# A change to a kernel

A Trainium2 kernel in raw Bass. Each change is traced through the code before it is run; then its result is given, and at the end why.

## The inputs

From the reference program:

~~~python
kernel_name = 'mk_conv_attn_hybrid_d2_conv_nchw128_r4_a0959e'
~~~

The reference program's inputs, by name, type and shape:

~~~text
x: float32 [32, 32, 16, 25]
L0_conv_A_learned: float32 [25, 25]
L0_conv_A_flat: float32 [25, 25]
L0_conv_A_intra: float32 [25, 25]
L0_conv_A_inter: float32 [25, 25]
L0_conv_Wgc: float32 [32, 32]
L0_conv_bn_gc: float32 [4, 32]
L0_conv_Wb1: float32 [8, 32]
L0_conv_bn_b1: float32 [4, 8]
L0_conv_Wt1: float32 [8, 8, 5]
L0_conv_bn_t1: float32 [4, 8]
L0_conv_Wb2: float32 [8, 32]
L0_conv_bn_b2: float32 [4, 8]
L0_conv_Wt2: float32 [8, 8, 5]
L0_conv_bn_t2: float32 [4, 8]
L0_conv_Wb3: float32 [8, 32]
L0_conv_bn_b3: float32 [4, 8]
L0_conv_bn_p3: float32 [4, 8]
L0_conv_Wb4: float32 [8, 32]
L0_conv_bn_b4: float32 [4, 8]
L1_attn_rotation_params: float32 [1024]
L1_attn_entangle_params: float32 [1024]
L1_attn_Wq: float32 [32, 32]
L1_attn_Wk: float32 [32, 32]
L1_attn_Wv: float32 [32, 32]
L1_ffn_W: float32 [32, 32]
L1_ffn_V: float32 [32, 32]
L1_ffn_gamma: float32 [32]
L1_ffn_beta: float32 [32]
~~~

## The kernel

This version passes the check below. Parts that the changes do not touch are left out, as marked.

~~~python
from contextlib import ExitStack
import numpy as np
import concourse.bass as bass
from concourse import mybir
F32 = mybir.dt.float32
BF16 = mybir.dt.bfloat16
I32 = mybir.dt.int32
ALU = mybir.AluOpType
ACT = mybir.ActivationFunctionType
B, C, T, V = 32, 32, 16, 25
N = T * V
NB = 4
G = B // NB
PAIRS = G // 2
P = NB * C
BR, CB, K = 4, C // 4, 5
CH = C // 2
TT, MT = 4, 100
OUTER = (-2, -1, 1, 2)
PAD = 4 * V
BN_EPS = LN_EPS = 1e-5
L = 10
NC = N // L
UNROLL = 5
# ... lines 25 to 33 stand in the diff
    for name, width in entries:
# ... lines 35 to 46 stand in the diff
        def sb(name, shape, dt=F32):
            return ctx.enter_context(nc.sbuf_tensor(name, shape, dt))
        def sem(name):
            return ctx.enter_context(nc.semaphore(name))
        cst = sb("cst", [P, ALL_W])
        def c_(name, rows=P):
# ... lines 53 to 62 stand in the diff
        wsc = sb("wsc", [P, P])
        diag = sb("diag", [P, P])
        flag = sb("flag", [1, 1], I32)
        ps = ctx.enter_context(nc.psum_tensor("ps", [P, 8, 512], F32))
        sq = [sb(f"sq{h}", [P, N])[:, :] for h in range(2)]
# ... lines 68 to 77 stand in the diff
            cut[0] += width
            return a if dt == F32 else a.bitcast(dt)
        xks = piece(2 * TT * P).rearrange("p (g n) -> p g n", g=2)
        xk = [xks[:, h, :] for h in range(2)]
        y0 = [piece(N) for _ in range(2)]
        y4 = [piece(N) for _ in range(2)]
# ... lines 84 to 91 stand in the diff
                  for _ in range(2))
        rk = [piece(N) for _ in range(2)]
        rq = [piece(N) for _ in range(2)]
# ... lines 95 to 117 stand in the diff
        def col(n, w=1, rows=P):
            return small[0:rows, n:n + w]
        rowsum, dmax, dln, dcol = (col(n, 1, MT) for n in range(4))
        bn_ln, bn_r, bn_s, bn_ms, bn_h = (col(4 + 3 * n, 3) for n in range(5))
        bn_s2, bn_h2 = col(19, 3), col(22, 3)
        mv, mm, tot, m2, vv, lnv, rsv, scl, msc, shf, okc = (
# ... lines 124 to 131 stand in the diff
        zeroed, abs_done, dve_c, act_c, pe_c, prep_done = (
            sem(n) for n in ("zeroed", "abs_done", "dve_c", "act_c", "pe_c", "prep_done"))
        (v_mixed, y0_ready, mixed, y_ready, branched, zp_ready, mx_ready, u_ready, u_act, pooled, tapped, ts_ready,
         t0_ready) = (
# ... lines 136 to 145 stand in the diff
                             "pv_done", "rden_ready", "nrm_ready", "t1_ready"))
        centered2, sq2_ready, var2_done, ln2_ready, rs2_ready, xl2_ready, wx_done, stat_ready = (
            sem(n) for n in ("centered2", "sq2_ready", "var2_done", "ln2_ready", "rs2_ready", "xl2_ready",
                             "wx_done", "stat_ready"))
        bn_c, bn_pe, bn_act, wsc_ready, start_ok, cmp_c, cmp_pe, flag_ok, added = (
            sem(n) for n in ("bn_c", "bn_pe", "bn_act", "wsc_ready", "start_ok", "cmp_c", "cmp_pe", "flag_ok",
                             "added"))
        pre = [sem("pre0"), sem("pre1")]
        y_ok = [sem("y_ok0"), sem("y_ok1")]
        CREDIT = 2
        CREDIT1 = 1
        CREDIT_DMA = 16
# ... lines 158 to 163 stand in the diff
            return tap_in[par][j][C * k:C * k + C, :], zp[par][C * j:C * j + C, o:o + N]
        def at(t, g):
            return t[:, bass.ds(g, 1), :].rearrange("p o n -> p (o n)")
        block = ctx.enter_context(nc.Block())
        @block.sync
        def _(sp):
# ... lines 170 to 179 stand in the diff
                    kpp, qpp = kp[par], qp[par]
                    for scratch, lo, hi, part in (
                            (dka, 0, 2, kpp[:, 0:1].to_broadcast([P, 2, N])),
                            (dka, 2, 4, kpp[:, 1:2].to_broadcast([P, 2, N])),
                            (dqa, 0, 2, qpp[:, 1:3]), (dqa, 2, 4, qpp[:, 1:3]),
                            (dkb, 0, 2, kpp[:, 0:3:2]),
                            (dqb, 0, 2, qpp[:, 0:2])):
                        sp.dma_start(scratch[bass.ds(g, 1), :, N * lo:N * hi].rearrange("o p (s n) -> (o p) s n", n=N),
# ... lines 188 to 221 stand in the diff
                    sp.dma_start(out[g:g + OUT_G].rearrange("g p n -> p g n"),
                                 outs[:, g:g + OUT_G, :]).then_inc(out_done, 16)
                sp.wait_ge(out_done, 16 * (G // OUT_G) * sums)
            store_output(1)
            sp.wait_ge(flag_ok, 1)
            with sp.If(sp.value_load(flag[0:1, 0:1], min_val=0, max_val=1) != 0):
                store_output(2)
# ... lines 229 to 235 stand in the diff
                nc.gpsimd.memset(t, v).then_inc(zeroed, 1)
            pool.wait_ge(zeroed, len(fills))
            pool.wait_ge(early_in, 16)
            with pool.Fori(0, PAIRS) as i:
                a, b, f = (ep[:, s, :] for s in range(3))
                pool.wait_ge(es_ready, 2 * i + 2 + CREDIT)
                pool.wait_ge(e_stored, 16 * i + CREDIT_DMA)
                nc.gpsimd.tensor_tensor(a, es, c_("not_first").to_broadcast([P, N]), ALU.mult).then_inc(e_step, 1)
                pool.wait_ge(e_step, 3 * i + 1)
                nc.gpsimd.tensor_tensor(es, es, a, ALU.add).then_inc(e_step, 1)
                pool.wait_ge(e_step, 3 * i + 2)
                nc.gpsimd.tensor_tensor(b, es, c_("third").to_broadcast([P, N]), ALU.mult).then_inc(e_step, 1)
                pool.wait_ge(e_step, 3 * i + 3)
                nc.gpsimd.tensor_tensor(f, es, b, ALU.add).then_inc(e_ready, 1)
            def values(g, par):
                nc.gpsimd.tensor_copy(vb[:, par, :], at(vst, g)).then_inc(vb_ready, 1)
            def residual(g):
# ... lines 253 to 258 stand in the diff
                for par in range(2):
                    residual(2 * i + par)
                    values(2 * i + 2 + par, par)
            residual(G - 2)
        @block.scalar
        def _(act):
            act.dma_start(cst[:, 0:LATE_W], consts[:, 0:LATE_W]).then_inc(late_in, 16)
            nc.scalar.preload_act_table_set("natural_log_exp_and_others")
            act.wait_ge(early_in, 16)
            nc.scalar.activation(dd, c_("al", MT), ACT.Abs, accum_out=rowsum)
            nc.scalar.activation(t2, c_("alT", MT), ACT.Abs).then_inc(abs_done, 1)
            nc.scalar.activation(bn_ln, c_("bn_v"), ACT.Ln, bias=c_("eps")).then_inc(act_c, 1)
            act.wait_ge(act_c, 1)
            nc.scalar.activation(bn_r, bn_ln, ACT.Exp, scale=-0.5).then_inc(act_c, 1)
# ... lines 273 to 275 left out
            nc.scalar.activation(dcol, dln, ACT.Exp, scale=-0.5).then_inc(act_c, 1)
# ... lines 277 to 282 left out
            def branches(i):
                for par in range(2):
                    act.wait_ge(branched, 2 * i + par + 1)
                    for lo, hi, f in ((0, 96, ACT.Relu), (96, P, ACT.Identity)):
                        last = nc.scalar.activation(zp[par][lo:hi, PAD:PAD + N], ps[lo:hi, 2 * par, 0:N], f,
                                                    bias=bn_h2[lo:hi, S_Z:S_Z + 1], scale=bn_s2[lo:hi, S_Z:S_Z + 1])
                    last.then_inc(zp_ready, 1)
                for par in range(2):
                    act.wait_ge(zp_ready, 2 * i + par + 1)
                    for k in ACT_TAPS:
                        last = nc.scalar.copy(*tap_input(par, 1, k))
# ... lines 294 to 300 left out
            def squares(i):
# ... lines 302 to 304 left out
            def inverse_roots(i):
                for par in range(2):
                    act.wait_ge(var_done, 2 * i + par + 1)
                    nc.scalar.activation(rstd[par], ps[:, 5 + 2 * par, 0:N], ACT.Ln,
                                         bias=c_("eps")).then_inc(ln_ready, 1)
                for par in range(2):
                    act.wait_ge(ln_ready, 2 * i + par + 1)
                    nc.scalar.activation(rstd[par], rstd[par], ACT.Exp, scale=-0.5).then_inc(rstd_ready, 1)
            def kq_firsts(i):
                for par in range(2):
                    g = 2 * i + par
                    act.wait_ge(kq_done, g + 1)
                    act.wait_ge(kq_stored[par], 96 * i + CREDIT_DMA)
                    for parts, slot, s, n, ready in ((kp, K_AT[0], sqk, 4, k1_ready), (qp, Q_AT[0], sqq, 5, q1_ready)):
                        nc.scalar.copy(parts[par][:, slot, :], ps[:, n + 2 * par, 0:N])
                        nc.scalar.activation(s[par], ps[:, n + 2 * par, 0:N], ACT.Square).then_inc(ready, 1)
            def v_and_squares(i):
# ... lines 322 to 328 stand in the diff
                    nc.scalar.copy(es[lo:hi], ps[lo:hi, 5 + 2 * par, 0:N]).then_inc(es_ready, 1)
            y_relu(0)
            branches(0)
            t_relu(0)
            with act.Fori(0, PAIRS - 1) as i:
                squares(i)
                y_relu(i + 1)
                inverse_roots(i)
                branches(i + 1)
                kq_firsts(i)
# ... lines 339 to 351 stand in the diff
                    act.wait_ge(centered2, g + 1)
                    nc.scalar.activation(sq2, ps[:, 6, 0:N], ACT.Square).then_inc(sq2_ready, 1)
                elif step == 1:
                    act.wait_ge(var2_done, g + 1)
                    nc.scalar.activation(rs2, ps[:, 7, 0:N], ACT.Ln, bias=c_("eps")).then_inc(ln2_ready, 1)
                else:
                    act.wait_ge(ln2_ready, g + 1)
                    nc.scalar.activation(rs2, rs2, ACT.Exp, scale=-0.5).then_inc(rs2_ready, 1)
            def weights(g, par):
# ... lines 361 to 380 stand in the diff
                    if u:
                        outer(0, 0, u - 1)
            weights(1, 1)
# ... lines 384 to 390 stand in the diff
            for step in range(3):
                norm2(G - 1, step)
            act.wait_ge(bn_c, 4)
            nc.scalar.activation(lnv, vv, ACT.Ln, bias=c_("eps")).then_inc(bn_act, 1)
            act.wait_ge(bn_act, 1)
            nc.scalar.activation(rsv, lnv, ACT.Exp, scale=-0.5).then_inc(bn_act, 1)
# ... lines 397 to 399 left out
            def steps(base, count):
                with act.Fori(0, count // UNROLL) as i:
                    for k, bank in enumerate(BANKS):
                        s = UNROLL * i + k
                        for h in range(2):
                            act.wait_ge(pre[h], base + s + 1)
                            nc.scalar.activation(
                                yb[:, bass.ds(s + 1, 1), 4 * h:4 * h + 4, :].rearrange("p o g c -> p (o g c)"),
                                ps[:, 4 * h + bank, 0:HALF], ACT.Sigmoid, bias=shf).then_inc(y_ok[h], 1)
# ... lines 409 to 415 left out
        def _(dve):
# ... lines 417 to 421 left out
            dve.wait_ge(early_in, 16)
# ... lines 423 to 433 left out
            link(nc.vector.scalar_tensor_tensor(out=ia, in0=ps[0:MT, 2, 0:MT], scalar=dcol,
                                                in1=c_("ident", MT)[:, 0:MT], op0=ALU.mult, op1=ALU.add))
            dve.wait_ge(pe_c, 3)
            nc.vector.tensor_copy(mlo[:, 0, :], ps[0:MT, 2, 0:MT])
            link(nc.vector.tensor_copy(t2, ps[0:MT, 3, 0:MT]))
            dve.wait_ge(pe_c, 6)
# ... lines 440 to 446 stand in the diff
                    nc.vector.tensor_copy(y0[par], ps[:, 2 * par, 0:N]).then_inc(y0_ready, 1)
            def tap_inputs(i):
                for par in range(2):
# ... lines 450 to 454 left out
                    for j in range(2):
                        for k in range(len(OUTER)):
                            if j == 0 or k not in ACT_TAPS:
                                last = nc.vector.tensor_copy(*tap_input(par, j, k))
                        last.then_inc(u_ready, 1)
# ... lines 460 to 462 left out
            def add_x(i):
                for par in range(2):
                    dve.wait_ge(tapped, 2 * i + par + 1)
                    nc.vector.scalar_tensor_tensor(out=ts[par], in0=ps[:, 2 * par + 1, 0:N],
                                                   scalar=bn_s2[:, S_POST:S_POST + 1], in1=at(t0, 2 * i + par),
                                                   op0=ALU.mult, op1=ALU.add).then_inc(ts_ready, 1)
            def norm(i):
                for par in range(2):
                    g = 2 * i + par
                    dve.wait_ge(rstd_ready, g + 1)
                    nc.vector.tensor_tensor(xl[par], ps[:, 4 + 2 * par, 0:N], rstd[par],
                                            ALU.mult).then_inc(xl_ready, 1)
            def rests(i):
                for par in range(2):
# ... lines 477 to 481 left out
                    nc.vector.tensor_tensor(rq[par], ps[:, 5 + 2 * par, 0:N], qp[par][:, Q_AT[0], :],
                                            ALU.subtract).then_inc(rq_ready, 1)
            def parts(i):
                for par in range(2):
                    g = 2 * i + par
                    for n, (r, p, slots) in enumerate(((rk, kp, K_AT), (rq, qp, Q_AT))):
                        dve.wait_ge((rk_ready, rq_ready)[n], g + 1)
                        nc.vector.tensor_copy(p[par][:, slots[1], :], r[par]).then_inc(seconds, 1)
                    for n, (r, p, slots) in enumerate(((rk, kp, K_AT), (rq, qp, Q_AT))):
# ... lines 491 to 496 stand in the diff
            add_x(0)
            with dve.Fori(0, PAIRS - 1) as i:
                y_copy(i + 1)
                norm(i)
                tap_inputs(i + 1)
# ... lines 502 to 525 stand in the diff
            def quotient(g, first=False):
                dve.wait_ge(pv_done, g + 1)
                dve.wait_ge(rden_ready, g + 1)
                if not first:
                    dve.wait_ge(t1_ready, g)
# ... lines 531 to 537 stand in the diff
                dve.wait_ge(wx_done, g + 1)
                nc.vector.bn_stats(at(stat, g), ps[:, 7, 0:N]).then_inc(stat_ready, 1)
# ... lines 540 to 547 stand in the diff
                        reciprocals(g - 1, first=not norms)
                    if products and u == 4:
                        quotient(g - 1, first=not norms)
                    if norms and u == 3:
                        norm2(g - 2)
            dve.wait_ge(e_done, G)
            attend(0, 0, False, False)
            attend(1, 1, True, False)
# ... lines 556 to 563 stand in the diff
            nc.vector.tensor_tensor(t0[:, G - 1, :], t0[:, G - 1, :], nrm, ALU.add).then_inc(t1_ready, 1)
            norm2(G - 1)
# ... lines 566 to 577 left out
            nc.vector.tensor_tensor(m2, tot[:, 0:1], tot[:, 0:1], ALU.mult).then_inc(cmp_c, 1)
# ... lines 579 to 581 left out
            blink(nc.vector.tensor_tensor(scl, rsv, c_("gamma"), ALU.mult))
            blink(nc.vector.tensor_scalar(diag[:, :], c_("ident"), scl, None, ALU.mult))
            blink(nc.vector.tensor_tensor(msc, tot[:, 0:1], scl, ALU.mult))
            blink(nc.vector.tensor_tensor(shf, c_("beta"), msc, ALU.subtract))
            nc.vector.memset(yb[:, 0, :, :], 0.0).then_inc(start_ok, 1)
# ... lines 587 to 596 left out
            def add_residual():
                with dve.Fori(0, L // UNROLL) as i:
                    for k in range(UNROLL):
                        j = UNROLL * i + k
                        for h in range(2):
                            dve.wait_ge(y_ok[h], L + j + 1 + CREDIT)
                        nc.vector.tensor_tensor(by_step(outs, j), by_step(t0, j),
                                                yb[:, bass.ds(j + 1, 1), :, :].rearrange("p o g c -> p (o g c)"),
                                                ALU.add).then_inc(added, 1)
            add_residual()
            dve.wait_ge(cmp_c, 3)
            nc.vector.tensor_tensor(yd, yb[:, L, :, :], ys, ALU.subtract).then_inc(cmp_c, 1)
            dve.wait_ge(cmp_c, 4)
            nc.vector.tensor_tensor(ys, yd, yd, ALU.mult).then_inc(cmp_c, 1)
            dve.wait_ge(cmp_c, 5)
            nc.vector.tensor_scalar(yd, ys, MEET, None, ALU.is_le, ALU.add, accum_out=okc).then_inc(cmp_c, 1)
# ... lines 613 to 616 left out
            with dve.If(dve.value_load(flag[0:1, 0:1], min_val=0, max_val=1) != 0):
                with dve.Fori(0, NC - 1) as k:
                    chain(2 * L + L * k)
                for h in range(2):
                    dve.wait_ge(y_ok[h], 2 * L + L * (NC - 1) + CREDIT)
                dve.wait_ge(out_done, 16 * (G // OUT_G))
                add_residual()
# ... lines 624 to 630 stand in the diff
            pe.wait_ge(dve_c, 2)
            mm_(ps[0:MT, 2, 0:MT], t2, dd, start=True, stop=True).then_inc(pe_c, 1)
            pe.wait_ge(dve_c, 9)
            mm_(ps[0:MT, 2, 0:MT], c_("intraT", MT), ia, start=True, stop=True).then_inc(pe_c, 1)
            mm_(ps[0:MT, 3, 0:MT], c_("interT", MT), ia, start=True, stop=True).then_inc(pe_c, 1)
            pe.wait_ge(dve_c, 10)
            mm_(ps[0:MT, 0, 0:MT], c_("flatT", MT), t2, start=True, stop=True).then_inc(pe_c, 1)
            pe.wait_ge(late_in, 16)
            mm_(ps[:, 6, 0:P], c_("rotT"), c_("wqT"), start=True, stop=True).then_inc(pe_c, 1)
            mm_(ps[:, 7, 0:P], c_("entT"), c_("wkT"), start=True, stop=True).then_inc(pe_c, 1)
            pe.wait_ge(prep_done, 1)
            def mix_v(i):
                pe.wait_ge(x_tok_in, 16 * i + 16)
                for par in range(2):
                    if not isinstance(i, int):
                        pe.wait_ge(zp_ready, 2 * i + par - 1)
                    for tt in range(TT):
                        for h in range(2):
                            o = P * tt + NB * CH * h
                            last = mm_(ps[NB * CH * h:NB * CH * (h + 1), 2 * par, MT * tt:MT * tt + MT],
                                       xk[par][0:MT, o:o + NB * CH], mlo[:, h, :], start=True, stop=True,
                                       skip_group_check=True)
                    last.then_inc(v_mixed, 1)
            def mix_c(i):
                for par in range(2):
# ... lines 656 to 658 left out
                    mm_(ps[:, 2 * par + 1, 0:N], c_("mix"), y0[par], start=True, stop=True).then_inc(mixed, 1)
            def branches(i):
                for par in range(2):
                    pe.wait_ge(y_ready, 2 * i + par + 1)
                    mm_(ps[:, 2 * par, 0:N], c_("branch"), y4[par], start=True, stop=True).then_inc(branched, 1)
            def taps(i):
                for par in range(2):
# ... lines 666 to 673 left out
                    mm_(ps[:, 2 * par + 1, 0:N], c_("middle"), zp[par][:, PAD:PAD + N],
                        start=False, stop=True).then_inc(tapped, 1)
            def center(i):
                for par in range(2):
# ... lines 678 to 683 stand in the diff
                    g = 2 * i + par
                    pe.wait_ge(sq_ready, g + 1)
                    pe.wait_ge(es_ready, g + 1)
                    mm_(ps[:, 5 + 2 * par, 0:N], c_("mean"), sq[par], start=True, stop=True).then_inc(var_done, 1)
            def project_kq(i):
                for par in range(2):
                    pe.wait_ge(xl_ready, 2 * i + par + 1)
                    mm_(ps[:, 4 + 2 * par, 0:N], aq[:, 1, :], xl[par], start=True, stop=True)
                    mm_(ps[:, 5 + 2 * par, 0:N], aq[:, 0, :], xl[par], start=True, stop=True).then_inc(kq_done, 1)
            def project_v(i):
# ... lines 694 to 702 stand in the diff
                        o = 2 * C * par + C * n
                        last = mm_(ps[o:o + C, 5 + 2 * par, 0:N], c_("sel"), s[par], start=True, stop=True,
                                   skip_group_check=True)
                    last.then_inc(e_done, 1)
# ... lines 707 to 710 left out
            with pe.Fori(0, PAIRS - 1) as i:
                mix_v(i + 1)
                center(i)
                mix_c(i + 1)
                variance(i)
                branches(i + 1)
# ... lines 717 to 753 stand in the diff
                mm_(ps[:, 6, 0:N], c_("center"), at(t0, g), start=True, stop=True).then_inc(centered2, 1)
            def variance2(g):
                pe.wait_ge(sq2_ready, g + 1)
                pe.wait_ge(stat_ready, g + 1)
# ... lines 758 to 799 stand in the diff
            variance2(G - 1)
            wx(G - 1)
            pe.wait_ge(bn_c, 3)
            mm_(ps[:, 5, 0:2], c_("avg4"), mm, start=True, stop=True).then_inc(bn_pe, 1)
            pe.wait_ge(bn_c, 6)
            mm_(ps[:, 6, 0:P], c_("w"), diag[:, :], start=True, stop=True).then_inc(bn_pe, 1)
            pe.wait_ge(wsc_ready, 1)
            def steps(base, sweep, count):
                with pe.Fori(0, count // UNROLL) as i:
                    for k, bank in enumerate(BANKS):
# ... lines 810 to 812 left out
                        for h in range(2):
                            pe.wait_ge(y_ok[h], base + s + 1)
# ... lines 815 to 817 left out
                        for h in range(2):
                            pe.wait_ge(y_ok[h], base + s + CREDIT)
# ... lines 820 to 830 left out
def _blocks(a, n):
    r, c = a.shape
    m = np.zeros((n * r, n * c), a.dtype)
    for k in range(n):
        m[k * r:k * r + r, k * c:k * c + c] = a
    return m
def _constants(i):
    f = np.float32
    m = np.zeros((P, ALL_W), f)
    def put(name, a):
        o, w = COLUMNS[name]
        a = np.asarray(a)
        assert a.shape[1] == w, name
        m[0:a.shape[0], o:o + w] = a
# ... lines 845 to 850 left out
    for j, name in enumerate(("bn_b1", "bn_b2", "bn_b3", "bn_b4")):
        bn[:, C * j:C * j + C, 1] = np.tile(i["L0_conv_" + name], (1, NB))
# ... lines 853 to 861 left out
    r = np.arange(P)[:, None] % RB
    put("not_first", np.where(np.isin(r, (1, 2)), -1, 0).astype(f))
    put("third", np.where(r == 2, -1, 0).astype(f))
    put("gamma", np.tile(i["L1_ffn_gamma"], NB)[:, None])
# ... lines 866 to 871 stand in the diff
    middle = np.zeros((BR, NB, CB, NB, BR, CB), f)
    for b in range(NB):
        mix[:, b, :, b] = i["L0_conv_Wgc"].T.reshape(2, CH, C)
# ... lines 875 to 887 left out
    mean = np.full((C, C), 1 / C, f)
# ... lines 889 to 899 left out
    put("avg4", np.tile(np.eye(C, dtype=f) / NB, (NB, NB)))
# ... lines 901 to 915 left out
~~~

## The check

Each version is built for the chip and then run in the instruction-level simulator with its race detector on. The run must end, and the outputs must be finite and agree with the reference within bounds. A version can fail by a data race, a semaphore race, a deadlock, NaN or inf, wrong values, a read of memory that it has not written, or a refusal by the build. The simulator fills memory that was never written with NaN and refuses most reads of bytes that still belong to an earlier tile. The race detector takes semaphore waits and drains, with what follows from them, as order. Queue order serves between TensorE's matmuls and transposes, except in the row-tile case below; on another engine it does not order a compute instruction's write after an earlier compute instruction's read, whatever the distance. It also counts as data races, when nothing orders them, two engines on one PSUM bank and 32-partition quadrant, reads included; two matmuls from different row tiles of one tiling mode into one bank and quadrant; and two Pool instructions in which different Q7 cores both read or both write the same 16 partitions, the cores being counted from each operand's start partition. A wait on an engine's compute instruction covers its earlier compute instructions. Most reads of SBUF or PSUM bytes last written under another tensor's name are refused, padding included.

## Change 1, to the kernel above

~~~diff
--- before.py
+++ after.py
@@ -25,9 +25,15 @@
 BANKS = (0, 1, 2, 3, 1)
 COLS = G * NC
 HALF = COLS // 2
-PROB = NB * TT * N
+FULL = N // P
+TAIL = N - FULL * P
+TILES = NB * FULL + 1
+UNITS = (TILES + 1) // 2
+ADDS = NB * (FULL - 1)
+PROB = TILES * N
 RB = 8
 TWO_ONES = float(np.frombuffer(np.uint32(0x3F803F80).tobytes(), np.float32)[0])
+ARENA = 12600
 MEET = (2.0 ** -18) ** 2
 COLUMNS = {}
 def _place(at, *entries):
@@ -35,12 +41,13 @@
         COLUMNS[name] = (at, width)
         at += width
     return at
-MIX_AT = _place(0, ("center", P), ("mean", P), ("wT", P), ("w", P), ("vT", P), ("avg4", P))
+MIX_AT = _place(0, ("center", P), ("mean", P), ("wT", P), ("w", P), ("vT", P), ("avg4", P), ("tail_ones", P))
 LATE_W = _place(MIX_AT, ("mix", P), ("branch", P), ("taps", 2 * P), ("middle", P), ("rotT", P), ("wqT", P),
                 ("entT", P), ("wkT", P), ("wvT", P), ("sel", C))
 KEEP_AT = _place(LATE_W, ("al", MT), ("alT", MT), ("intraT", MT), ("interT", MT), ("flatT", MT))
 ALL_W = _place(KEEP_AT, ("ident", P), ("bn_g", 3), ("bn_b", 3), ("bn_m", 3), ("bn_v", 3), ("keep", 3), ("pass", 3),
-               ("not_first", 1), ("third", 1), ("gamma", 1), ("beta", 1), ("eps", 1), ("ones", C))
+               ("not_first", 1), ("third", 1), ("gamma", 1), ("beta", 1), ("eps", 1), ("in_tail", 1),
+               ("ones", C))
 assert KEEP_AT - MIX_AT >= NB * N
 def build(nc, x_tok, x, consts, out):
     with ExitStack() as ctx:
@@ -53,10 +60,14 @@
             o, w = COLUMNS[name]
             return cst[0:rows, o:o + w]
         t0 = sb("t0", [P, G, N])
-        vst = sb("vst", [MT, G, 4 * P])
-        stacks = sb("stacks", [P, 4 * B * N // 2])
-        arena = sb("arena", [P, 2 * PROB + N])
-        vb = sb("vb", [MT, 2, 4 * P])
+        vst = sb("vst", [P, G, 4 * P])
+        ka, kb, qa, qb = ([sb(f"{name}{h}", [P, NB, N], BF16) for h in range(2)] for name in ("ka", "kb", "qa", "qb"))
+        xl2 = sb("xl2", [P, G, N])
+        yb = sb("yb", [P, L + 1, G, NC])
+        ys, yd = (sb(name, [P, G, NC])[:, :, :] for name in ("ys", "yd"))
+        outs = sb("outs", [P, G, N])
+        arena = sb("arena", [P, ARENA])
+        vb = sb("vb", [P, 2, 4 * P])
         prep = sb("prep", [P, 2 * P + 5 * MT])
         small = sb("small", [P, 64])
         stat = sb("stat", [P, G, 6])
@@ -68,10 +79,6 @@
         aq = prep[:, 0:2 * P].rearrange("p (k n) -> p k n", k=2)
         mlo = prep[0:MT, 2 * P:2 * P + 2 * MT].rearrange("p (k n) -> p k n", k=2)
         t2, ia, dd = (prep[0:MT, 2 * P + n * MT:2 * P + n * MT + MT] for n in (2, 3, 4))
-        def stack(n):
-            w = B * N // 2
-            return stacks[:, n * w:(n + 1) * w].bitcast(BF16).rearrange("p (b n) -> p b n", n=N)
-        ka, kb, qa, qb = (stack(n) for n in range(4))
         cut = [0]
         def piece(width, dt=F32):
             a = arena[:, cut[0]:cut[0] + width]
@@ -84,8 +91,8 @@
         zp = [piece(N + 2 * PAD) for _ in range(2)]
         tap_in = [[piece(N) for _ in range(2)] for _ in range(2)]
         mx, ts = y0, y4
-        assert cut[0] <= PROB
-        cut[0] = PROB
+        at_1 = max(cut[0], PROB)
+        cut[0] = at_1
         rstd = [piece(N) for _ in range(2)]
         xl = [piece(N) for _ in range(2)]
         kp, qp = ([piece(3 * N // 2, BF16).rearrange("p (s n) -> p s n", n=N) for _ in range(2)]
@@ -95,23 +102,12 @@
         es = piece(N)
         ep = piece(3 * N // 2, BF16).rearrange("p (s n) -> p s n", n=N)
         sqk, sqq = sq, rstd
-        assert cut[0] <= 2 * PROB + N
-        prob = [arena[0:MT, h * PROB:(h + 1) * PROB].rearrange("p (b k n) -> p b k n", b=NB, k=TT)
-                for h in range(2)]
-        rden = arena[:, 2 * PROB:2 * PROB + N]
-        psum = cst[0:MT, MIX_AT:MIX_AT + NB * N].rearrange("p (b n) -> p b n", b=NB)
+        assert max(cut[0], at_1 + PROB + N) <= ARENA
+        prob = [arena[:, o:o + PROB].rearrange("p (k n) -> p k n", k=TILES) for o in (0, at_1)]
+        rden = arena[:, at_1 + PROB:at_1 + PROB + N]
+        psum = cst[:, MIX_AT:MIX_AT + NB * N].rearrange("p (b n) -> p b n", b=NB)
         nrm, sq2 = sq
         rs2 = prep[:, 0:N]
-        xl2 = stacks[:, 0:G * 2 * N].rearrange("p (g n) -> p g n", g=G)
-        def xs(g):
-            return xl2[:, bass.ds(g, 1), 0:N].rearrange("p o n -> p (o n)")
-        at_y = B * N // 2
-        yb = stacks[:, at_y:at_y + (L + 1) * COLS].rearrange("p (s g c) -> p s g c", s=L + 1, g=G)
-        at_y += (L + 1) * COLS
-        ys, yd = (stacks[:, at_y + n * COLS:at_y + (n + 1) * COLS].rearrange("p (g c) -> p g c", g=G)
-                  for n in range(2))
-        at_y += 2 * COLS
-        outs = stacks[:, at_y:at_y + G * N].rearrange("p (g n) -> p g n", n=N)
         dka, dqa, dkb, dqb = (nc.dram_tensor(name, [G, P, n * N], BF16, kind="Internal").ap()
                               for name, n in (("dka", 4), ("dqa", 4), ("dkb", 2), ("dqb", 2)))
         de = nc.dram_tensor("de", [PAIRS, P, N], BF16, kind="Internal").ap()
@@ -124,8 +120,8 @@
             col(25, 2), col(27, 2), col(29, 2), *(col(n) for n in range(31, 39)))
         S_GC, S_Z, S_POST = 0, 1, 2
         K_AT, Q_AT = (0, 1, 2), (1, 2, 0)
-        early_in, late_in, x_tok_in, x_in, one_rows, e_rows_in, e_stored, out_done = (
-            sem(n) for n in ("early_in", "late_in", "x_tok_in", "x_in", "one_rows", "e_rows_in",
+        early_in, late_in, x_tok_in, x_in, one_rows, e_stored, out_done = (
+            sem(n) for n in ("early_in", "late_in", "x_tok_in", "x_in", "one_rows",
                              "e_stored", "out_done"))
         kq_stored = [sem("kq_stored0"), sem("kq_stored1")]
         stack_in = [sem("stack_in0"), sem("stack_in1")]
@@ -136,10 +132,10 @@
             sem(n) for n in ("v_mixed", "y0_ready", "mixed", "y_ready", "branched", "zp_ready", "mx_ready",
                              "u_ready", "u_act", "pooled", "tapped", "ts_ready", "t0_ready"))
         (centered, sq_ready, var_done, ln_ready, rstd_ready, xl_ready, kq_done, k1_ready, q1_ready, rk_ready,
-         rq_ready, seconds, parts_ready, v_done, v_ready, e_done, es_ready, e_step, e_ready) = (
+         rq_ready, seconds, parts_ready, v_done, v_ready, tail_ready, e_done, es_ready, e_step, e_ready) = (
             sem(n) for n in ("centered", "sq_ready", "var_done", "ln_ready", "rstd_ready", "xl_ready", "kq_done",
                              "k1_ready", "q1_ready", "rk_ready", "rq_ready", "seconds", "parts_ready", "v_done",
-                             "v_ready", "e_done", "es_ready", "e_step", "e_ready"))
+                             "v_ready", "tail_ready", "e_done", "es_ready", "e_step", "e_ready"))
         (s_done, e1_done, p_ready, part_sum, psum_ready, sums_done, vb_ready, pv_done, rden_ready, nrm_ready,
          t1_ready) = (
             sem(n) for n in ("s_done", "e1_done", "p_ready", "part_sum", "psum_ready", "sums_done", "vb_ready",
@@ -158,6 +154,10 @@
         OUT_G = 2
         def by_step(t, s):
             return t[:, :, :].rearrange("p g (c s) -> p s (g c)", s=L)[:, bass.ds(s, 1), :].rearrange("p o n -> p (o n)")
+        def tiles(u):
+            return 2 * u, min(2 * u + 2, TILES)
+        def slot(par, u):
+            return (par * UNITS + u) % 2
         ACT_TAPS = (2, 3)
         def tap_input(par, j, k):
             o = PAD + V * OUTER[k] * (j + 1)
@@ -170,10 +170,7 @@
             sp.dma_start(cst[:, LATE_W:], consts[:, LATE_W:]).then_inc(early_in, 16)
             def load_tokens(i):
                 sp.dma_start(xks[0:MT], x_tok[2 * i:2 * i + 2].rearrange("g p n -> p g n")).then_inc(x_tok_in, 16)
-            def block_in(dst, first, rows, src, g, done):
-                sp.dma_start(dst[first:first + rows, bass.ds(NB * g, NB), :], src).then_inc(done, 16)
-            def stack(i):
-                later = not isinstance(i, int) or i > 0
+            def store(i):
                 for par in range(2):
                     g = 2 * i + par
                     sp.wait_ge(parts_ready, 2 * g + 2)
@@ -188,34 +185,36 @@
                                      part).then_inc(kq_stored[par], 16)
                 sp.wait_ge(e_ready, i + 1 + CREDIT1)
                 sp.dma_start(de[bass.ds(i, 1)].rearrange("o p n -> p (o n)"), ep[:, 2, :]).then_inc(e_stored, 16)
-                for par in range(2):
-                    g = 2 * i + par
-                    if later:
-                        sp.wait_ge(stack_in[par], 16 * 4 * i)
-                    sp.wait_ge(kq_stored[par], 96 * i + 96 + CREDIT_DMA)
-                    for dst, scratch, n in ((ka, dka, 4), (qa, dqa, 4), (kb, dkb, 2), (qb, dqb, 2)):
-                        block_in(dst, 0, n * C, scratch[bass.ds(g, 1)].rearrange(
-                            "o (b c) (s n) -> (c s) (o b) n", b=NB, n=N), g, stack_in[par])
-                if later:
-                    sp.wait_ge(e_rows_in, 16 * 4 * i)
+            def load_operands(i, par):
+                g = 2 * i + par
+                sp.wait_ge(kq_stored[par], 96 * i + 96 + CREDIT_DMA)
                 sp.wait_ge(e_stored, 16 * i + 16 + CREDIT_DMA)
+                for dst, scratch, n in ((ka, dka, 4), (qa, dqa, 4), (kb, dkb, 2), (qb, dqb, 2)):
+                    sp.dma_start(dst[par][0:n * C, :, :], scratch[bass.ds(g, 1)].rearrange(
+                        "o (b c) (s n) -> (c s) (o b) n", b=NB, n=N)).then_inc(stack_in[par], 16)
                 rows = de[bass.ds(i, 1)].rearrange("o (g h b r) n -> g h r (o b) n", g=2, h=2, b=NB)
-                for par in range(2):
-                    block_in(kb, 2 * C, 3, rows[par, 0, 0:3], 2 * i + par, e_rows_in)
-                    block_in(qb, 2 * C + 3, 3, rows[par, 1, 0:3], 2 * i + par, e_rows_in)
+                for h, (dst, row) in enumerate(((kb, 2 * C), (qb, 2 * C + 3))):
+                    sp.dma_start(dst[par][row:row + 3, :, :], rows[par, h, 0:3]).then_inc(stack_in[par], 16)
             load_tokens(0)
             sp.dma_start(t0[:, :, :], x.rearrange("g p n -> p g n")).then_inc(x_in, 16)
             for s in (*kq_stored, e_stored):
                 sp.sem_inc(s, CREDIT_DMA)
-            sp.wait_ge(zeroed, 6)
-            sp.dma_start(kb[67:70, :, :], qb[64:67, :, :]).then_inc(one_rows, 16)
+            sp.wait_ge(zeroed, 8)
+            for h in range(2):
+                sp.dma_start(kb[h][67:70, :, :], qb[h][64:67, :, :]).then_inc(one_rows, 16)
+            sp.wait_ge(one_rows, 32)
             for i in range(PAIRS - 1):
                 sp.wait_ge(v_mixed, 2 * i + 2)
                 load_tokens(i + 1)
-                if i >= 2:
-                    stack(i - 2)
-            with sp.Fori(PAIRS - 3, PAIRS) as i:
-                stack(i)
+            store(0)
+            for par in range(2):
+                load_operands(0, par)
+            with sp.Fori(1, PAIRS) as i:
+                store(i)
+            with sp.Fori(1, PAIRS) as i:
+                for par in range(2):
+                    sp.wait_ge(s_done, UNITS * (2 * i + par - 1))
+                    load_operands(i, par)
             def store_output(sums):
                 sp.wait_ge(added, L * sums)
                 for g in range(0, G, OUT_G):
@@ -229,7 +228,9 @@
         @block.gpsimd
         def _(pool):
             fills = [(zp[h][:, o:o + PAD], 0.0) for h in range(2) for o in (0, PAD + N)]
-            fills += [(t[64:96, :, :].rearrange("p b n -> p (b n)").bitcast(F32), v) for t, v in ((kb, 0.0), (qb, TWO_ONES))]
+            fills += [(t[h][64:96, :, :].rearrange("p b n -> p (b n)").bitcast(F32), v)
+                      for t, v in ((kb, 0.0), (qb, TWO_ONES)) for h in range(2)]
+            fills.append((vst[:, :, P * FULL:], 0.0))
             for n, (t, v) in enumerate(fills):
                 if n:
                     pool.wait_ge(zeroed, n)
@@ -253,6 +254,7 @@
                 pool.wait_ge(nrm_ready, g + 1)
                 nc.gpsimd.tensor_tensor(at(t0, g), at(t0, g), nrm, ALU.add).then_inc(t1_ready, 1)
             pool.wait_ge(v_ready, G + CREDIT)
+            pool.wait_ge(tail_ready, G + CREDIT)
             for par in range(2):
                 values(par, par)
             with pool.Fori(0, PAIRS - 1) as i:
@@ -322,7 +324,8 @@
                 for par in range(2):
                     g = 2 * i + par
                     act.wait_ge(v_done, g + 1)
-                    nc.scalar.copy(at(vst, g), ps[0:MT, 4 + 2 * par, :]).then_inc(v_ready, 1)
+                    nc.scalar.copy(vst[:, bass.ds(g, 1), 0:P * FULL].rearrange("p o n -> p (o n)"),
+                                   ps[:, 4 + 2 * par, 0:P * FULL]).then_inc(v_ready, 1)
                     act.wait_ge(e_done, g + 1)
                     act.wait_ge(e_ready, i + 1)
                     lo, hi = 2 * C * par, 2 * C * (par + 1)
@@ -339,13 +342,15 @@
                 t_relu(i + 1)
                 v_and_squares(i)
             def inner(g, par, u):
-                act.wait_ge(s_done, 8 * g + u + 1)
-                nc.scalar.activation(prob[par][:, u // 2, 2 * (u % 2):2 * (u % 2) + 2, :],
-                                     ps[0:MT, 2 * (u % 2):2 * (u % 2) + 2, 0:N], ACT.Exp,
+                act.wait_ge(s_done, UNITS * g + u + 1)
+                lo, hi = tiles(u)
+                o = 2 * slot(par, u)
+                nc.scalar.activation(prob[par][:, lo:hi, :], ps[:, o:o + hi - lo, 0:N], ACT.Exp,
                                      scale=2.0).then_inc(e1_done, 1)
             def outer(g, par, u):
-                act.wait_ge(e1_done, 8 * g + u + 1)
-                p = prob[par][:, u // 2, 2 * (u % 2):2 * (u % 2) + 2, :]
+                act.wait_ge(e1_done, UNITS * g + u + 1)
+                lo, hi = tiles(u)
+                p = prob[par][:, lo:hi, :]
                 nc.scalar.activation(p, p, ACT.Exp).then_inc(p_ready, 1)
             def norm2(g, step):
                 if step == 0:
@@ -361,20 +366,19 @@
                 first = isinstance(g, int)
                 if not first:
                     act.wait_ge(pv_done, g - 1)
-                for u in range(8):
+                for u in range(UNITS):
                     if first and g == 1 and u == 2:
                         for h in range(2):
                             act.wait_ge(kq_stored[h], 96 * PAIRS + CREDIT_DMA)
-                    if first and g == 1 and u == 6:
-                        act.wait_ge(e_stored, 16 * PAIRS + CREDIT_DMA)
                     inner(g, par, u)
                     if u:
                         outer(g, par, u - 1)
                     elif not first or g:
-                        outer(g - 1, 1 - par, 7)
+                        outer(g - 1, 1 - par, UNITS - 1)
                     if not first and u in (1, 3, 4):
                         norm2(g - 2, (1, 3, 4).index(u))
-            for step, first, end in ((squares, 0, 2), (inverse_roots, 2, 3), (kq_firsts, 3, 5), (v_and_squares, 5, 8)):
+            for step, first, end in ((squares, 0, 2), (inverse_roots, 2, 3), (kq_firsts, 3, 5),
+                                       (v_and_squares, 5, UNITS)):
                 step(PAIRS - 1)
                 for u in range(first, end):
                     inner(0, 0, u)
@@ -384,7 +388,7 @@
             with act.Fori(1, PAIRS) as i:
                 for par in range(2):
                     weights(2 * i + par, par)
-            outer(G - 1, 1, 7)
+            outer(G - 1, 1, UNITS - 1)
             norm2(G - 2, 0)
             norm2(G - 2, 1)
             norm2(G - 2, 2)
@@ -440,7 +444,7 @@
             nc.vector.tensor_copy(mlo[:, 1, :], ps[0:MT, 0, 0:MT])
             nc.vector.tensor_copy(aq[:, 0, :], ps[:, 6, 0:P])
             nc.vector.tensor_copy(aq[:, 1, :], ps[:, 7, 0:P]).then_inc(prep_done, 1)
-            dve.wait_ge(zeroed, 4)
+            dve.wait_ge(zeroed, 9)
             def y_copy(i):
                 for par in range(2):
                     dve.wait_ge(v_mixed, 2 * i + par + 1)
@@ -491,6 +495,16 @@
                         dve.wait_ge(seconds, 2 * g + n + 1)
                         nc.vector.tensor_tensor(p[par][:, slots[2], :], r[par], p[par][:, slots[1], :],
                                                 ALU.subtract).then_inc(parts_ready, 1)
+            def tail_values(i):
+                for par in range(2):
+                    g = 2 * i + par
+                    dve.wait_ge(v_ready, g + 1 + CREDIT)
+                    for b in range(NB):
+                        o = P * FULL + C * b
+                        last = nc.vector.tensor_scalar(
+                            vst[C * b:C * b + C, bass.ds(g, 1), o:o + C].rearrange("p o n -> p (o n)"),
+                            ps[C * b:C * b + C, 4 + 2 * par, o:o + C], c_("in_tail")[C * b:C * b + C], None, ALU.mult)
+                    last.then_inc(tail_ready, 1)
             dve.wait_ge(x_in, 16)
             y_copy(0)
             tap_inputs(0)
@@ -502,24 +516,29 @@
                 rests(i)
                 add_x(i + 1)
                 parts(i)
+                tail_values(i)
             norm(PAIRS - 1)
             rests(PAIRS - 1)
             parts(PAIRS - 1)
+            tail_values(PAIRS - 1)
             def add_tiles(g, par, u):
-                p = prob[par][:, u // 2, :, :]
-                dst = psum[:, u // 2, :]
-                n = 12 * g + 3 * (u // 2)
-                dve.wait_ge(p_ready, 8 * g + u + 1)
-                if u % 2 == 0:
-                    nc.vector.tensor_tensor(dst, p[:, 0, :], p[:, 1, :], ALU.add).then_inc(part_sum, 1)
-                else:
-                    for k in (2, 3):
-                        dve.wait_ge(part_sum, n + k - 1)
-                        nc.vector.tensor_tensor(dst, dst, p[:, k, :], ALU.add).then_inc(part_sum, 1)
+                dve.wait_ge(p_ready, UNITS * g + u + 1)
+                for t in range(*tiles(u)):
+                    b, k = divmod(t, FULL)
+                    if b == NB or k == 0:
+                        continue
+                    dst = psum[:, b, :]
+                    if k == 1:
+                        a = prob[par][:, t - 1, :]
+                    else:
+                        a = dst
+                        dve.wait_ge(part_sum, ADDS * g + (FULL - 1) * b + k - 1)
+                    nc.vector.tensor_tensor(dst, a, prob[par][:, t, :], ALU.add).then_inc(part_sum, 1)
             def reciprocals(g, first=False):
                 dve.wait_ge(sums_done, g + 1)
                 if first:
-                    dve.wait_ge(e_stored, 16 * PAIRS + CREDIT_DMA)
+                    for h in range(2):
+                        dve.wait_ge(kq_stored[h], 96 * PAIRS + CREDIT_DMA)
                 else:
                     dve.wait_ge(nrm_ready, g)
                 nc.vector.reciprocal(rden, ps[:, 5, 0:N]).then_inc(rden_ready, 1)
@@ -531,7 +550,7 @@
                 nc.vector.tensor_tensor(nrm, ps[:, 4, 0:N], rden, ALU.mult).then_inc(nrm_ready, 1)
             def norm2(g):
                 dve.wait_ge(rs2_ready, g + 1)
-                nc.vector.tensor_tensor(xs(g).rearrange("p (s c) -> p s c", s=L),
+                nc.vector.tensor_tensor(at(xl2, g).rearrange("p (s c) -> p s c", s=L),
                                         ps[:, 6, 0:N].rearrange("p (c s) -> p s c", s=L),
                                         rs2.rearrange("p (c s) -> p s c", s=L), ALU.mult).then_inc(xl2_ready, 1)
             def stats(g):
@@ -540,8 +559,8 @@
             def attend(g, par, products, norms):
                 if products:
                     dve.wait_ge(sums_done, g)
-                for u in range(8):
-                    if u == 7 and norms:
+                for u in range(UNITS - 1):
+                    if u == UNITS - 2 and norms:
                         stats(g - 2)
                     add_tiles(g, par, u)
                     if products and u == 1:
@@ -556,8 +575,8 @@
             with dve.Fori(1, PAIRS) as i:
                 for par in range(2):
                     attend(2 * i + par, par, True, True)
+            reciprocals(G - 1)
             norm2(G - 2)
-            reciprocals(G - 1)
             stats(G - 2)
             quotient(G - 1)
             dve.wait_ge(nrm_ready, G)
@@ -624,7 +643,7 @@
         @block.tensor
         def _(pe):
             mm_ = nc.tensor.matmul
-            for s in (v_ready, es_ready, *y_ok):
+            for s in (v_ready, tail_ready, es_ready, *y_ok):
                 pe.sem_inc(s, CREDIT)
             for s in (e_ready, xl2_ready, stat_ready):
                 pe.sem_inc(s, CREDIT1)
@@ -678,6 +697,7 @@
                     g = 2 * i + par
                     pe.wait_ge(t0_ready, g + 1)
                     pe.wait_ge(v_ready, g + 1)
+                    pe.wait_ge(tail_ready, g + 1)
                     mm_(ps[:, 4 + 2 * par, 0:N], c_("center"), at(t0, g), start=True, stop=True).then_inc(centered, 1)
             def variance(i):
                 for par in range(2):
@@ -694,9 +714,13 @@
                 for par in range(2):
                     g = 2 * i + par
                     pe.wait_ge(rk_ready, g + 1)
-                    for tt in range(TT):
-                        last = mm_(ps[0:MT, 4 + 2 * par, P * tt:P * tt + P], xl[par][:, MT * tt:MT * tt + MT],
-                                   c_("wvT"), start=True, stop=True, skip_group_check=True)
+                    for k in range(FULL):
+                        mm_(ps[:, 4 + 2 * par, P * k:P * k + P], xl[par][:, P * k:P * k + P], c_("wvT"),
+                            start=True, stop=True, skip_group_check=True)
+                    for b in range(NB):
+                        o = P * FULL + C * b
+                        last = mm_(ps[C * b:C * b + C, 4 + 2 * par, o:o + C], xl[par][:, N - C:N],
+                                   c_("wvT")[:, C * b:C * b + C], start=True, stop=True, skip_group_check=True)
                     last.then_inc(v_done, 1)
                     pe.wait_ge(rq_ready, g + 1)
                     for n, s in enumerate((sqk, sqq)):
@@ -717,37 +741,44 @@
                 project_kq(i)
                 taps(i + 1)
                 project_v(i)
-            def scores(g, u):
+            def scores(g, par, u):
                 if u >= 2 or not isinstance(g, int) or g > 0:
-                    pe.wait_ge(e1_done, 8 * g + u - 1)
-                for k in range(2):
-                    o = MT * (2 * (u % 2) + k)
-                    dst = ps[0:MT, 2 * (u % 2) + k, 0:N]
-                    for kk, qq, rows, first in ((ka, qa, P, True), (kb, qb, 96, False)):
-                        last = mm_(dst, kk[0:rows, bass.ds(NB * g + u // 2, 1), o:o + MT].rearrange("p o n -> p (o n)"),
-                                   qq[0:rows, bass.ds(NB * g + u // 2, 1), :].rearrange("p o n -> p (o n)"),
-                                   start=first, stop=not first)
+                    pe.wait_ge(e1_done, UNITS * g + u - 1)
+                for t in range(*tiles(u)):
+                    bank = 2 * slot(par, u) + t % 2
+                    if t < TILES - 1:
+                        blocks = [(0, t // FULL, P * (t % FULL), P)]
+                    else:
+                        blocks = [(C * b, b, N - C, C) for b in range(NB)]
+                    for row, b, o, keys in blocks:
+                        for kk, qq, rows, first in ((ka, qa, P, True), (kb, qb, 96, False)):
+                            last = mm_(ps[row:row + keys, bank, 0:N],
+                                       kk[par][0:rows, b, o:o + keys], qq[par][0:rows, b, :],
+                                       start=first, stop=not first, skip_group_check=True)
                 last.then_inc(s_done, 1)
-            def sums(g, first):
-                pe.wait_ge(part_sum, 12 * g + 12)
+            def sums(g, par, first):
+                pe.wait_ge(part_sum, ADDS * (g + 1))
+                pe.wait_ge(p_ready, UNITS * (g + 1))
                 if not first:
                     pe.wait_ge(rden_ready, g)
                 for b in range(NB):
-                    last = mm_(ps[C * b:C * b + C, 5, 0:N], c_("ones", MT), psum[:, b, :], start=True, stop=True,
-                               skip_group_check=True)
-                last.then_inc(sums_done, 1)
+                    mm_(ps[C * b:C * b + C, 5, 0:N], c_("ones"), psum[:, b, :], start=True, stop=False,
+                        skip_group_check=True)
+                mm_(ps[:, 5, 0:N], c_("tail_ones"), prob[par][:, TILES - 1, :], start=False, stop=True,
+                    skip_group_check=True).then_inc(sums_done, 1)
             def products(g, par, k, first):
-                if k in (0, 2):
-                    pe.wait_ge(p_ready, 8 * g + 7 + k // 2)
                 if k == 0:
                     pe.wait_ge(vb_ready, g + 1)
                     if not first:
                         pe.wait_ge(nrm_ready, g)
+                pe.wait_ge(p_ready, UNITS * g + (TILES - 1 - FULL + k) // 2 + 1)
+                if k == FULL:
+                    mm_(ps[:, 4, 0:N], vb[:, par, P * k:P * k + P], prob[par][:, TILES - 1, :], start=False, stop=True,
+                        skip_group_check=True).then_inc(pv_done, 1)
+                    return
                 for b in range(NB):
-                    last = mm_(ps[C * b:C * b + C, 4, 0:N], vb[:, par, P * k + C * b:P * k + C * b + C],
-                               prob[par][:, b, k, :], start=(k == 0), stop=(k == TT - 1), skip_group_check=True)
-                if k == TT - 1:
-                    last.then_inc(pv_done, 1)
+                    mm_(ps[C * b:C * b + C, 4, 0:N], vb[:, par, P * k + C * b:P * k + C * b + C],
+                        prob[par][:, FULL * b + k, :], start=(k == 0), stop=False, skip_group_check=True)
             def center2(g):
                 pe.wait_ge(t1_ready, g + 1)
                 pe.wait_ge(xl2_ready, g + 1)
@@ -758,42 +789,39 @@
                 mm_(ps[:, 7, 0:N], c_("mean"), sq2, start=True, stop=True).then_inc(var2_done, 1)
             def wx(g):
                 pe.wait_ge(xl2_ready, g + 1 + CREDIT1)
-                mm_(ps[:, 7, 0:N], c_("wT"), xs(g), start=True, stop=True).then_inc(wx_done, 1)
+                mm_(ps[:, 7, 0:N], c_("wT"), at(xl2, g), start=True, stop=True).then_inc(wx_done, 1)
             def attend(g, par, prods, norms):
-                for u in range(8):
-                    scores(g, u)
+                for u in range(UNITS):
+                    scores(g, par, u)
                     if norms and u == 0:
                         center2(g - 2)
-                    if prods and 1 <= u < 5:
+                    if prods and 1 <= u <= FULL + 1:
                         products(g - 1, 1 - par, u - 1, first=not norms)
                     if prods and u == 2:
-                        sums(g - 1, first=not norms)
+                        sums(g - 1, 1 - par, first=not norms)
                     if norms and u == 2:
                         variance2(g - 2)
-                    if norms and u == 7:
+                    if norms and u == UNITS - 1:
                         wx(g - 2)
-            pe.wait_ge(one_rows, 16)
-            pe.wait_ge(stack_in[0], 16 * 4)
-            pe.wait_ge(e_rows_in, 16 * 4)
-            for step, first, end in ((center, 0, 2), (variance, 2, 3), (project_kq, 3, 5), (project_v, 5, 8)):
+            pe.wait_ge(stack_in[0], 96)
+            for step, first, end in ((center, 0, 2), (variance, 2, 3), (project_kq, 3, 5), (project_v, 5, UNITS)):
                 step(PAIRS - 1)
                 for u in range(first, end):
-                    scores(0, u)
+                    scores(0, 0, u)
             pe.wait_ge(v_ready, G + CREDIT)
             pe.wait_ge(es_ready, G + CREDIT)
-            pe.wait_ge(stack_in[1], 16 * 4)
+            pe.wait_ge(stack_in[1], 96)
             attend(1, 1, True, False)
             with pe.Fori(1, PAIRS) as i:
-                pe.wait_ge(e_rows_in, 16 * 4 * i + 16 * 4)
-                for par in range(2):
-                    g = 2 * i + par
-                    pe.wait_ge(stack_in[par], 16 * 4 * i + 16 * 4)
+                for par in range(2):
+                    g = 2 * i + par
+                    pe.wait_ge(stack_in[par], 96 * i + 96)
                     attend(g, par, True, True)
             center2(G - 2)
-            for k in range(TT):
+            for k in range(FULL + 1):
                 products(G - 1, 1, k, False)
                 if k == 1:
-                    sums(G - 1, False)
+                    sums(G - 1, 1, False)
                     variance2(G - 2)
             wx(G - 2)
             center2(G - 1)
@@ -866,6 +894,9 @@
     put("beta", np.tile(i["L1_ffn_beta"], NB)[:, None])
     put("eps", np.full((P, 1), LN_EPS, f))
     put("ones", np.ones((P, C), f))
+    in_tail = (np.arange(P)[:, None] % C >= C - TAIL).astype(f)
+    put("in_tail", in_tail)
+    put("tail_ones", in_tail * _blocks(np.ones((C, C), f), NB))
     mix = np.zeros((2, NB, CH, NB, C), f)
     branch = np.zeros((P, BR, NB, CB), f)
     taps = np.zeros((len(OUTER), NB, CB, 2, NB, BR, CB), f)
~~~

### Trace

1. The hunks in order.
 - Constants: FULL=3, TAIL=16, TILES=13, UNITS=7, ADDS=8, PROB=5200, ARENA=12600.
 - Columns: `tail_ones` and `in_tail` are new.
 - Tensors: `vst` and `vb` get 128 rows. `ka..qb` become two buffers each, and `xl2`, `yb`, `ys`, `yd`, `outs` get their own tensors. `prob` and `rden` move in `arena`.
 - Semaphores: `e_rows_in` goes and `tail_ready` comes.
 - SP: `store` and `load_operands` replace `stack`.
 - Pool: 9 fills, plus a `tail_ready` wait.
 - ACT: V copies of 384 columns, 7 units, no `e_stored` wait.
 - DVE: `tail_values`, a new `add_tiles`, and a changed first wait in `reciprocals`.
 - PE: 128-key tiles, a packed tail tile, new sums and products. Constants are filled.

2. Space. The first arena part is 1024+800+800+1200+1600=5424, so `at_1`=5424. The second adds 800+800+2400+1600+400+600=6600, giving 12024. `at_1+PROB+N`=11024. Both meet 12600. `stacks` was 25600 words; its replacements are 6400+3200+3520+640+3200=16960. Total use falls.

3. Do the new overlays keep their waits? `prob[1]` is 5424–10624: rstd (tiles 0,1), xl (2,3), kp (4–6), qp (7–9), rk (10,11), rq0 (12). `rden` is rq1, and `es` starts at 11024, outside both. So the removed `e_stored` waits guarded an overlap that is gone. Units 0 and 1 of g=1 follow ACT's own `e_done` and `v_done` waits for G. Units from u=2 follow `kq_stored` at 96*PAIRS+16, which stores reach only after `parts_ready`, hence after DVE's reads of rk and rq. `rden`'s first write waits for the same semaphores.

4. `prob[0]` covers 0–5200: tokens, y0, y4, zp and most of tap_in. `inner(0,0,0)` needs `s_done`, which PE raises after `center(PAIRS-1)` has waited for `t0_ready` 7 and 8. By then the taps and ts reads of pair 3 are finished, so the order stands.

5. PSUM slots. Global unit n=7g+u uses slot n%2, because `slot` adds par*7: g=0 runs 0,1,0,1,0,1,0 and g=1 starts at 1. `scores` waits `UNITS*g+u-1`, meaning unit n-2 has been read. For g=1, u=0 that is 6, so unit 5 of slot 1 is free. Tile 12 uses bank 2*slot, and ACT reads just that bank with hi-lo=1.

6. The tail tile writes partitions 32b..32b+31 from keys 368–399, four quadrants, each opened with its own `start` over K=128 and closed over K=96. A `first_mm` clears only its bank and the quadrants it writes, as the Trainium skill's PSUM page states, so the four groups do not disturb one another. Both operands start at partition 0, so no second row tile arises. All 128 rows are written before ACT reads them.

7. Does the overlap of keys 368–383 count twice? `in_tail` is 1 where p%32>=16, that is keys 384–399. `tail_values` multiplies V by it, and `tail_ones` masks the denominator. Off-diagonal blocks of `vst[:, :, 384:]` are zero from the ninth fill, and DVE waits `zeroed` 9 before writing there. The totals contain each key once.

8. Sums. In `add_tiles`, b=0 uses t=1,2; b=1 uses 4,5; b=2 uses 7,8; b=3 uses 10,11. All lie in units 0–5, so looping `UNITS - 1` suffices. For k=2 the wait 8g+2b+1 covers its first add. PE waits 8(g+1) and `p_ready` 7(g+1). The full-width `tail_ones` matmul then accumulates on bits set by four quadrant matmuls over the same 400 columns.

9. Products. The wait is (9+k)//2+1: 5, 6, 6, 7 for highest tiles 9, 10, 11, 12, which is exact. `vb` holds all 128 rows, copied after `v_ready` and `tail_ready` reach G+2. The k=3 matmul sets `pv_done`. PE's sums precede it, and they waited for DVE's adds, so ACT's `pv_done, g - 1` also frees the tail tile and DVE's operands.

10. Bank 4+2par has a new DVE reader. DVE waits `v_ready, g + 1 + CREDIT`, so ACT's read is over. The next writer waits `tail_ready, g + 1`; with credit 2 that means the tail of g-2. For g=2 the count 3 is tail 0. `products(0)` reaches bank 4 through `vb_ready`, behind every tail. The operands of `tail_values` share start quadrant b, and just one is PSUM.

11. SP's first trip: `store(0)` follows `v_mixed` 6, which `mix_v(2)` gives early in PE's trip i=1. `kq_firsts(1)` needs 112, and pair 0's stores can supply it because `parts(0)` precedes `tail_values(0)`. `load_operands(0,0)` needs 112 and `e_stored` 32. No later pair is required.

12. Can the later stores falsely satisfy `load_operands(1)`'s wait of 208? Pair 2 stores need `parts_ready`, hence `kq_firsts(2)`, which itself waited 208. Increments beyond 208 therefore start after pair 1 landed. `e_stored` has the same guard through Pool's `16 * i + CREDIT_DMA`.

13. Buffer reuse: g=2 loads wait `s_done` 7 and g=3 waits 14, the ends of scores 0 and 1; for g=7 the wait is 42, the end of scores 5. Six DMAs give 96 per load, and PE waits 96*i+96. The kb and qb fills (8) and `one_rows` 32 precede the first load, so PE inherits them through `stack_in`. Rows 67–69 of qb are not read by the one-row copy, which takes 64–66.

14. Does DVE's added wait close a cycle? `tail_values(i)` needs ACT's `v_and_squares(i)`, behind `t_relu(i+1)`; `add_x(i+1)` has already been issued. PE's `project_v(i)` follows `taps(i+1)`, fed by `tap_inputs(i+1)`, also earlier. `e_ready, i + 1` with one credit needs Pool step i-1, and `store(i-2)` feeds it. Nothing returns to the waiting DVE.

15. Attention, middle trip g=3: PE does sums(2) after scores u=2, which needs inner u=0. DVE norm2(1) at u=3 needs ACT's u=4 step, fed by scores 4. DVE stats at u=5 needs `wx(1)` at PE u=6, which needs DVE's norm2(1), already done, and ACT inner 4. It closes. At the end, `reciprocals(7)` needs sums(7), which needs 64 adds, 56 `p_ready` and `rden_ready` 7; each comes earlier.

16. psum overlays 1600 columns from `mix` into `intraT`; DVE first writes after `e_done, G`, beyond the last use of `sel` and `wvT`. `tail_ones` and `ones` lie outside the overlay. The sweep's users of `xl2` are left out; the printed writers and `wx` index [P, G, N] consistently.

17. Weighing: no fault was followed to the end. The riskiest new access is DVE's read of bank 4+2par in `tail_values`, closed by `pe.wait_ge(tail_ready, g + 1)` and DVE's `v_ready` wait. The packed tail's K=96, M=32 matmul and the unprinted `xl2` readers leave some doubt. The forecast is a pass.

Verdict before the run: it passes the check (chance of passing: 85 in 100).

### Result

The version passed the check.

## Why change 1 passed

A near version failed with a data race:

~~~text
PsumBankConflict: PSUM bank conflict (core 0): DVE READ(ps) and the earlier Activation READ(ps) both use PSUM bank 4, partitions 0-31, and nothing orders them: the earlier instruction is Activation instruction #46 and engine DVE is only synchronized with Activation instructions through #43.
Prior Instruction I-484 : ACT TensorCopy out=[dt.float32@vst_set:R[Activation_tmp_489][[4096, 128], [1, 384]]] in=[dt.float32@ps_set+2048:[[4096, 128], [1, 384]]]  update:S[v_ready]++1
[cut]
~~~

From that version to this one:

~~~diff
--- before.py
+++ after.py
@@ -499,5 +499,5 @@
                 for par in range(2):
                     g = 2 * i + par
-                    dve.wait_ge(v_done, g + 1)
+                    dve.wait_ge(v_ready, g + 1 + CREDIT)
                     for b in range(NB):
                         o = P * FULL + C * b
~~~

The easiest place to break is the new DVE read in `tail_values`. It reads `ps[C * b:C * b + C, 4 + 2 * par, o:o + C]`, columns 384 to 511 of the bank whose columns 0 to 383 ACT copies to `vst` in `v_and_squares`. The columns are disjoint and both are reads, yet the check counts two engines in one PSUM bank and quadrant. The Trainium skill's PSUM page likewise reports collisions for ScalarE reads against VectorE reads at disjoint columns.

`dve.wait_ge(v_ready, g + 1 + CREDIT)` keeps them apart. PE adds 2 to `v_ready` once and each ACT copy adds 1, so g + 3 needs g + 1 finished copies.

The near version waits on `v_done, g + 1`, which says only that PE's projection is done. ACT's copy and DVE's multiply may then start together. The message names that pair: the ACT copy of 384 columns that does `S[v_ready]++1`, and a DVE read of bank 4, partitions 0-31 (likely b=0, par=0). DVE was synchronized with ACT only through #43, while the copy is #46. That race on a chip was not run.

The trace in hindsight. The forecast was right. Step 10 decided it: it found the new DVE reader of bank 4+2par and closed it with `v_ready, g + 1 + CREDIT`, the very line that the near version lacks. Step 17 named the same access as the riskiest. Recounted: the arena ends at 12024 words against 12600, the waits of `products` are 5, 6, 6, 7, and the reuse waits for g=2, 3 and 7 are 7, 14 and 42. The result settles step 17's doubts for the simulator: the packed tail with K=96 and M=32 passed, and so did the unprinted readers of `xl2`, on which step 16 rested in part.

To carry over. When a change gives a second engine a read of a PSUM bank and 32-partition quadrant that another engine also reads, check that something orders the two reads, and not only each of them after the matmul that both read, even where the columns are disjoint.
